# A change to a kernel

A Trainium2 kernel in raw Bass. Each change is traced through the code before it is run; then its result is given, and at the end why.

## The inputs

The reference program's inputs, by name, type and shape:

~~~text
x: float32 [8192, 128]
adj: float32 [8192, 8192]
L0_gnn_kernels: float32 [2, 128, 64]
L0_gnn_att_kernels: float32 [2, 128]
L1_gnn_W1: float32 [128, 128]
L1_gnn_b1: float32 [128]
L1_gnn_W2: float32 [128, 128]
L1_gnn_b2: float32 [128]
~~~

## The kernel

This version passes the check below. Parts that the changes do not touch are left out, as marked.

~~~python
from contextlib import ExitStack
import numpy as np
import concourse.bass as bass
from concourse import mybir
from concourse.alu_op_type import AluOpType as ALU
ACT = mybir.ActivationFunctionType
AX_X = mybir.AxisListType.X
F32 = mybir.dt.float32
F16 = mybir.dt.float16
BF16 = mybir.dt.bfloat16
U32 = mybir.dt.uint32
P = 128
N = 8192
D = 128
H = 2
F = D // H
CH = 512
NB = CH // P
NC = N // CH
MT = N // P
WT = 4
NW = MT // WT
BODY = 2 * WT
PRIME = 8
NEIGHBOURS = 4
BIG = 2.0 ** 120
BOUND = 30.0
CAP = 80.0
YSCALE = 2.0 ** 11
EPS_LN = 1e-5
EPS_D2 = 1e-10
SLOPE = 0.1
LW = 8
NLW = MT // LW
def done(n):
    return PRIME + n
def resnorm_gnn_kernel(nc, x, adj, kernels, att, w1, b1, w2, b2, out):
    adj_t = nc.dram_tensor("adj_t", (NC, P, MT, CH), BF16).ap()
    y2_rows = nc.dram_tensor("y2_rows", (N, D), F32).ap()
    with ExitStack() as kept:
        x1 = kept.enter_context(nc.sbuf_tensor("x1", [P, MT, D], F32))
        deg = kept.enter_context(nc.sbuf_tensor("deg", [P, MT], F32))
        ident = kept.enter_context(nc.sbuf_tensor("ident", [P, P], F32))
        layer0(nc, x, adj, kernels, att, adj_t, x1, deg, ident)
        layer1(nc, w1, b1, w2, b2, adj_t, y2_rows, x1, deg, ident, out)
def layer0(nc, x, adj, kernels, att, adj_t, x1, deg, ident):
    with ExitStack() as ctx:
        def sb(name, shape, dt=F32):
            return ctx.enter_context(nc.sbuf_tensor(name, shape, dt))
        t = dict(
            self_row=sb("self_row", [P, H, N]),
            e_neigh=sb("e_neigh", [P, H, MT + 2]),
            score_col=sb("score_col", [P, 2 * H, MT + 2]),
            conv=sb("conv", [P, MT, H, F + 1]),
            ones=sb("ones", [P, P]),
            big_eye=sb("big_eye", [P, P], BF16),
            zero_bf=sb("zero_bf", [P, CH], BF16),
            one_bf=sb("one_bf", [P, 2], BF16),
            x_t=sb("x_t", [P, 2, CH]),
            w=sb("w", [P, 4, H, CH]),
            flag=sb("flag", [1, 1], U32),
        )
        project(nc, x, kernels, att, x1=x1, ident=ident, **t)
        attend(nc, adj, adj_t, x1=x1, deg=deg, ident=ident, **t)
def project(nc, x, kernels, att, x1, ident, self_row, e_neigh, score_col, conv, ones, big_eye, zero_bf,
            one_bf, x_t, w, flag):
    with ExitStack() as ctx:
        def sb(name, shape, dt=F32):
            return ctx.enter_context(nc.sbuf_tensor(name, shape, dt))
        def psum(name, shape):
            return ctx.enter_context(nc.psum_tensor(name, shape, F32))
        def sem(name):
            return ctx.enter_context(nc.semaphore(name))
        kcat = sb("kcat", [P, D])
        att_row = sb("att_row", [1, H * 2 * F])
        prod = sb("prod", [P, 2, H, F])
        w4 = sb("w4", [P, 2 * H])
        w_rep = sb("w_rep", [P, H, P])
# ... lines 79 to 104 left out
        def _(sp):
            sp.dma_start(kcat[:].rearrange("p (h f) -> p h f", h=H),
                         kernels.rearrange("h d f -> d h f")).then_inc(small_loaded, 16)
            sp.dma_start(att_row[:], att.rearrange("(a h) f -> a (h f)", a=1)).then_inc(small_loaded, 16)
            for s in range(2):
                sp.dma_start(xin[:, s], x_view[s]).then_inc(x_loaded[s], 16)
            sp.dma_start(x1[:], x.rearrange("(t p) d -> p t d", p=P)).then_inc(x1_loaded, 16)
            with sp.Fori(0, NC // 2 - 1) as g:
                for s in range(2):
                    sp.wait_ge(x_turned, 2 * g + s + 1)
                    sp.dma_start(xin[:, s], x_view[2 * g + s + 2]).then_inc(x_loaded[s], 16)
            sp.wait_ge(x1_loaded, 16)
        @block.gpsimd
        def _(pool):
            nc.gpsimd.memset(ones[:], 1.0).then_inc(const_made, 1)
            nc.gpsimd.memset(ident[:], 0.0).then_inc(const_made, 1)
            pool.wait_ge(const_made, 2)
            nc.gpsimd.affine_select(out=ident[:], in_=ident[:], compare_op=ALU.not_equal, fill=1.0,
                                    base=0, pattern=[[-1, P]], channel_multiplier=1).then_inc(const_made, 1)
            nc.gpsimd.memset(big_eye[:], 0.0).then_inc(const_made, 1)
            nc.gpsimd.memset(zero_bf[:], 0.0)
            nc.gpsimd.memset(one_bf[:], 1.0)
            nc.gpsimd.memset(conv[:, :, :, F:F + 1], 1.0)
            pool.wait_ge(const_made, 4)
            nc.gpsimd.affine_select(out=big_eye[:], in_=big_eye[:], compare_op=ALU.not_equal, fill=BIG,
                                    base=0, pattern=[[-1, P]], channel_multiplier=1).then_inc(const_made, 1)
        @block.tensor
        def _(pe):
            for s in (cols_done, rows_done):
                pe.sem_inc(s, PRIME)
            pe.wait_ge(const_made, 3)
            pe.wait_ge(small_loaded, 32)
            nc.tensor.matmul(cols_ps[:, 0, 0:2 * D], ones[0:1, :], att_row[0:1, :], start=True, stop=True) \
                .then_inc(att_spread, 1)
            pe.wait_ge(w_rep_made, 1)
            def turn(s, loads):
                pe.wait_ge(x_loaded[s], loads)
                for j in range(NB):
                    ins = nc.tensor.transpose(turned[:, s, j * P:(j + 1) * P], xin[:, s, j, :], ident[:])
                ins.then_inc(x_turned, 1)
            def products(c, s):
                pe.wait_ge(xt_copied, done(c + 1))
                pe.wait_ge(conv_kept, done(c - 1))
                for j in range(NB):
                    nc.tensor.matmul(conv_ps[:, s, j * P:(j + 1) * P], x_t[:, s, j * P:(j + 1) * P],
                                     kcat[:], start=True, stop=True)
                pe.wait_ge(cols_kept, done(c - 1))
                for j in range(NB):
                    ins = nc.tensor.matmul(cols_ps[:, s, j * 2 * H:(j + 1) * 2 * H], x_t[:, s, j * P:(j + 1) * P],
                                           w4[:], start=True, stop=True)
                ins.then_inc(cols_done, 1)
                pe.wait_ge(exp_kept, done(c))
                for h in range(H):
                    ins = nc.tensor.matmul(rows_ps[:, h, :], w_rep[:, h, :], x_t[:, s, :], start=True, stop=True)
                ins.then_inc(rows_done, 1)
            turn(0, 16)
# ... lines 161 to 173 left out
        def _(act):
            for s in (exp_kept, xt_copied):
                act.sem_inc(s, PRIME)
            def copy_xt(c, s):
                act.wait_ge(x_turned, c + 1)
                act.wait_ge(rows_done, done(c - 1))
                nc.scalar.activation(x_t[:, s, :], turned[:, s, :], ACT.Copy).then_inc(xt_copied, 1)
            def keep_rows(c):
                act.wait_ge(rows_done, done(c + 1))
                nc.scalar.activation(self_row[:, :, bass.ds(c * CH, CH)], rows_ps[:], ACT.Exp) \
                    .then_inc(exp_kept, 1)
# ... lines 185 to 196 left out
        def _(dve):
            steps = [0]
            def then(ins):
                steps[0] += 1
                ins.then_inc(step_done, 1)
                dve.wait_ge(step_done, steps[0])
# ... lines 203 to 212 left out
            for h in range(H):
                ins = nc.vector.tensor_scalar(w_rep[:, h, :], ones[:], w4[:, h:h + 1], None, ALU.mult)
            ins.then_inc(w_rep_made, 1)
            with dve.Fori(0, NC // 2) as g:
                for s in range(2):
# ... lines 218 to 225 left out
                    dve.wait_ge(exp_kept, done(c + 1))
                    for k, op in enumerate((ALU.max, ALU.min)):
                        nc.vector.tensor_reduce(lim[:, k, bass.ds(c, 1)], self_row[:, :, bass.ds(c * CH, CH)],
                                                mybir.AxisListType.XY, op)
            dve.wait_ge(cols_kept, done(NC))
            nc.vector.tensor_copy(score_col[:, :, MT:MT + 2], score_col[:, :, 0:2]).then_inc(cols_kept, 1)
            dve.wait_ge(exp_kept, done(NC + 1))
            for k, op in enumerate((ALU.max, ALU.min)):
                ins = nc.vector.tensor_reduce(lim[:, k, NC:NC + 1], e_neigh[:], mybir.AxisListType.XY, op)
            then(ins)
            for k, op in enumerate((ALU.max, ALU.min)):
                ins = nc.vector.tensor_reduce(edge[:, k:k + 1], lim[:, k, :], AX_X, op)
            then(ins)
            nc.vector.tensor_scalar(edge[:, 2:3], edge[:, 0:1], float(np.exp(BOUND)), None, ALU.is_gt)
            then(nc.vector.tensor_scalar(edge[:, 3:4], edge[:, 1:2], float(np.exp(-BOUND)), None, ALU.is_lt))
            nc.vector.tensor_tensor(edge[:, 0:1], edge[:, 2:3], edge[:, 3:4], ALU.add).then_inc(edge_done, 1)
            dve.wait_ge(flag_summed, 1)
            nc.vector.tensor_scalar(flag[:], rows_ps[0:1, 0, 0:1], 0.5, None, ALU.is_gt)
def attend(nc, adj, adj_t, x1, deg, ident, self_row, e_neigh, score_col, conv, ones, big_eye, zero_bf,
           one_bf, x_t, w, flag):
    with ExitStack() as ctx:
        def sb(name, shape, dt=F32):
            return ctx.enter_context(nc.sbuf_tensor(name, shape, dt))
        def psum(name, shape):
            return ctx.enter_context(nc.psum_tensor(name, shape, F32))
        def sem(name):
            return ctx.enter_context(nc.semaphore(name))
        adj_f = sb("adj_f", [P, 2, NB, WT * P])
        adj_m1 = sb("adj_m1", [P, 2, NB, WT * P], BF16)
        at = sb("at", [P, 2, WT, CH], BF16)
        u = sb("u", [P, 4, H, CH])
        conv_win = sb("conv_win", [P, 2, WT, H, F + 1])
        rden = sb("rden", [P, H, NB])
        row_top = sb("row_top", [P, H, NB])
        acc_sb = x_t[0:F + 1]
        mask = psum("mask", [P, 2, CH])
        acc = psum("acc", [P, 2, H, CH])
        fin = psum("fin", [P, 2, CH])
        FIN = NB * (F + 1)
        DEG = CH - NB
# ... lines 266 to 268 left out
        cast_done = sem("cast_done")
        cast2_done = sem("cast2_done")
        gate = sem("gate")
        gate_dve = sem("gate_dve")
        gate_pe = sem("gate_pe")
        mask_done = sem("mask_done")
        raw_done = sem("raw_done")
        raised_done = sem("raised_done")
        u_done = sem("u_done")
        relu_done = sem("relu_done")
        exp_done = sem("exp_done")
        weight_done = sem("weight_done")
        sum_done = sem("sum_done")
        at_done = sem("at_done")
        deg_done = sem("deg_done")
        acc_copied = sem("acc_copied")
        turn_done = sem("turn_done")
        rden_done = sem("rden_done")
        fin_read = sem("fin_read")
        row_loaded = [sem("row_loaded0"), sem("row_loaded1")]
        row_cast = sem("row_cast")
        row_masked = sem("row_masked")
        row_max = sem("row_max")
        row_turned = sem("row_turned")
        col_step = sem("col_step")
# ... lines 294 to 297 left out
        GC = NW // 2
        LAST = NC * GC
        block = ctx.enter_context(nc.Block())
        @block.sync
        def _(sp):
            def find_maxima():
                with sp.Fori(0, LAST) as g:
                    for s in range(2):
                        sp.wait_ge(row_cast, done(2 * g + s - 1))
                        sp.dma_start(adj_f[:, s], adj_view[g // GC, (g % GC) * 2 + s]).then_inc(row_loaded[s], 16)
                sp.wait_ge(row_cast, done(2 * LAST))
            def weigh():
                for s in range(2):
                    sp.dma_start(adj_f[:, s], adj_view[0, s]).then_inc(adj_loaded[s], 16)
                    sp.dma_start(conv_win[:, s], conv[:, s * WT:(s + 1) * WT]).then_inc(win_loaded[s], 16)
                sp.wait_ge(cast_done, done(NB // 2))
                sp.wait_ge(cast2_done, done(NB // 2))
                sp.dma_start(adj_f[:, 0], adj_view[0, 2]).then_inc(adj_loaded[0], 16)
                with sp.Fori(0, LAST) as g:
                    for s in range(2):
                        win = 2 * g + s
                        nxt, nxt3, s3 = (g + 1) % LAST, (g + 1 + s) % LAST, (s + 1) % 2
                        sp.wait_ge(cast_done, done(NB // 2 * (win + 2)))
                        sp.wait_ge(cast2_done, done(NB // 2 * (win + 2)))
                        sp.dma_start(adj_f[:, s3], adj_view[nxt3 // GC, (nxt3 % GC) * 2 + s3]) \
                            .then_inc(adj_loaded[s3], 16)
                        sp.wait_ge(at_done, done(WT * (win + 1)))
                        sp.dma_start(adj_t[g // GC, :, bass.ds(((g % GC) * 2 + s) * WT, WT), :], at[:, s]) \
                            .then_inc(at_stored[s], 16)
                        sp.wait_ge(sum_done, done(WT * (win + 1)))
                        sp.dma_start(conv_win[:, s], conv[:, bass.ds((nxt % GC * 2 + s) * WT, WT)]) \
                            .then_inc(win_loaded[s], 16)
                for s in range(2):
                    sp.wait_ge(adj_loaded[s], 16 * (LAST + 2 - s))
                    sp.wait_ge(at_stored[s], 16 * (LAST + 1))
                    sp.wait_ge(win_loaded[s], 16 * (LAST + 1))
# ... lines 334 to 336 left out
            weigh()
        @block.gpsimd
        def _(pool):
            for s in at_stored:
                pool.sem_inc(s, 16)
            for s in (cast_done, at_done, row_cast):
                pool.sem_inc(s, PRIME)
            def find_maxima():
                with pool.Fori(0, LAST) as g:
                    for s in range(2):
                        pool.wait_ge(row_loaded[s], 16 * (g + 1))
                        pool.wait_ge(row_masked, done(WT * (2 * g + s - 1)))
                        pool.sem_inc(gate, 1)
                        nc.gpsimd.tensor_scalar(adj_m1[:, s], adj_f[:, s], 1.0, -1.0, ALU.mult, ALU.add) \
                            .then_inc(row_cast, 1)
                pool.wait_ge(row_masked, done(WT * 2 * LAST))
            def cast(s, j):
                nc.gpsimd.tensor_scalar(adj_m1[:, s, j], adj_f[:, s, j], 1.0, -1.0, ALU.mult, ALU.add) \
                    .then_inc(cast_done, 1)
            def weigh():
                for s in range(2):
                    pool.wait_ge(adj_loaded[s], 16)
                    for j in range(NB // 2):
                        cast(s, j)
                with pool.Fori(0, LAST) as g:
                    for s in range(2):
                        pool.wait_ge(at_stored[s], 16 * (g + 1))
                        pool.wait_ge(deg_done, done(WT * (2 * g + s - 1)))
                        for t in range(WT):
                            pool.wait_ge(weight_done, done((2 * g + s) * WT + t + 1))
                            pool.sem_inc(gate, 1)
                            nc.gpsimd.tensor_scalar(at[:, s, t, :], u[:, t, 0, :], 0.0, None, ALU.is_gt) \
                                .then_inc(at_done, 1)
                            if t == 0:
                                pool.wait_ge(adj_loaded[s], 16 * (g + 2))
                                pool.wait_ge(mask_done, done((2 * g + s + 1) * WT))
                                pool.sem_inc(gate, 1)
                            if t % 2 == 0:
                                cast(s, t // 2)
            beyond = pool.value_load(flag[0:1, 0:1], min_val=0, max_val=1)
            with pool.If(beyond == 1):
                find_maxima()
            weigh()
        @block.tensor
        def _(pe):
            for s in (mask_done, sum_done, deg_done, turn_done, row_masked, row_turned):
                pe.sem_inc(s, PRIME)
            def make_mask(slot, s, t):
                for j in range(NB):
                    ins = nc.tensor.matmul(mask[:, slot, j * P:(j + 1) * P], adj_m1[:, s, j, t * P:(t + 1) * P],
                                           big_eye[:], start=True, stop=True)
                return ins
            def find_maxima():
                with pe.Fori(0, NC) as c:
                    with pe.Fori(0, GC) as g:
                        for k in range(BODY):
                            unit = c * MT + g * BODY + k
                            pe.wait_ge(row_cast, done((c * GC + g) * 2 + k // WT + 1))
                            pe.wait_ge(row_max, done(unit - 1))
                            make_mask(k % 2, k // WT, k % WT).then_inc(row_masked, 1)
                    pe.wait_ge(row_max, done(MT * (c + 1)))
                    pe.wait_ge(row_kept, done(c))
                    for h in range(H):
                        for j in range(NB):
                            ins = nc.tensor.transpose(acc[:, 0, h, j * P:(j + 1) * P], w[:, 0, h, j * P:(j + 1) * P],
                                                      ident[:])
                    ins.then_inc(row_turned, 1)
                    pe.wait_ge(col_spread, c + 1)
                    for h in range(H):
                        for j in range(NB):
                            ins = nc.tensor.matmul(acc[:, 1, h, j * P:(j + 1) * P], w[:, 1, h, j * P:(j + 1) * P],
                                                   ident[:], start=True, stop=True)
                    ins.then_inc(row_spread, 1)
            def masked(unit, win, slot, s, t):
                if t == 0:
                    pe.wait_ge(cast_done, done(NB // 2 * (win + 1)))
                    pe.wait_ge(cast2_done, done(NB // 2 * (win + 1)))
                pe.wait_ge(u_done, done(unit - 1))
                make_mask(slot, s, t).then_inc(mask_done, 1)
            def begin(c):
                pe.wait_ge(acc_copied, done(c - 1))
                pe.wait_ge(fin_read, done(H * (c - 1)))
                for h in range(H):
                    nc.tensor.matmul(acc[:, bass.ds(c % 2, 1), h, :], zero_bf[:, 0:P], zero_bf[:],
                                     start=True, stop=False, skip_group_check=True)
                nc.tensor.matmul(fin[:, bass.ds(c % 2, 1), DEG:CH], zero_bf[:, 0:P], zero_bf[:, 0:NB],
                                 start=True, stop=False, skip_group_check=True)
            def body(c, g, closing):
                for k in range(BODY):
                    unit = c * MT + g * BODY + k
                    if k % WT == 0:
                        pe.wait_ge(win_loaded[k // WT], 16 * (c * GC + g + 1))
                    pe.wait_ge(weight_done, done(unit + 1))
                    for h in range(H):
                        ins = nc.tensor.matmul(acc[0:F + 1, bass.ds(c % 2, 1), h, :],
                                               conv_win[:, k // WT, k % WT, h, :], u[:, k % 4, h, :],
                                               start=False, stop=False, skip_group_check=True)
                    ins.then_inc(sum_done, 1)
                    masked(unit + WT, (c * GC + g) * 2 + k // WT + 1, k % 2, (k // WT + 1) % 2, k % WT)
                    pe.wait_ge(at_done, done(unit + 1))
                    for j in range(NB):
                        ins = nc.tensor.matmul(fin[:, bass.ds(c % 2, 1), DEG + j:DEG + j + 1],
                                               at[:, k // WT, k % WT, j * P:(j + 1) * P],
                                               one_bf[:, 0:1], start=False, stop=False, skip_group_check=True)
                    ins.then_inc(deg_done, 1)
                    if closing and k in (3, 6):
                        turn(c - 1, (k - 3) // 3)
            def turn(c, h):
                pe.wait_ge(acc_copied, done(c + 1))
                pe.wait_ge(fin_read, done(H * c + h))
                pe.sem_inc(gate_pe, 1)
                for j in range(NB):
                    ins = nc.tensor.matmul(fin[:, bass.ds(c % 2, 1), j * (F + 1):(j + 1) * (F + 1)],
                                           acc_sb[:, h, j * P:(j + 1) * P], ident[0:F + 1, 0:F + 1],
                                           start=(j == 0), stop=(j == NB - 1),
                                           skip_group_check=True)
                ins.then_inc(turn_done, 1)
            def weigh():
                for k in range(WT):
                    masked(k, 0, k % 2, 0, k)
                begin(0)
                with pe.Fori(0, GC) as g:
                    body(0, g, False)
                with pe.Fori(1, NC) as c:
                    begin(c)
                    body(c, 0, True)
                    with pe.Fori(1, GC) as g:
                        body(c, g, False)
                for h in range(H):
                    turn(NC - 1, h)
            beyond = pe.value_load(flag[0:1, 0:1], min_val=0, max_val=1)
            with pe.If(beyond == 1):
                find_maxima()
            weigh()
        @block.scalar
        def _(act):
            for s in (cast2_done, raised_done, relu_done, exp_done, acc_copied, row_kept):
                act.sem_inc(s, PRIME)
            def find_maxima():
                with act.Fori(0, NC) as c:
                    act.wait_ge(row_spread, c + 1)
                    nc.scalar.activation(self_row[:, :, bass.ds(c * CH, CH)], acc[:, 1], ACT.Copy) \
                        .then_inc(row_kept, 1)
            def raise_(unit, slot):
                act.wait_ge(raw_done, done(unit + 1))
                nc.scalar.activation(u[:, slot], u[:, slot], ACT.Exp).then_inc(raised_done, 1)
            def relu(unit, slot):
                act.wait_ge(u_done, done(unit + 1))
                nc.scalar.activation(w[:, slot], u[:, slot], ACT.Relu, bias=1.0, scale=-1.0) \
                    .then_inc(relu_done, 1)
            def exp(unit, slot):
                act.wait_ge(relu_done, done(unit + 1))
                nc.scalar.activation(w[:, slot], w[:, slot], ACT.Exp, scale=-1.0).then_inc(exp_done, 1)
            def cast(s, j):
                nc.scalar.activation(adj_m1[:, s, j], adj_f[:, s, j], ACT.Copy, bias=-1.0).then_inc(cast2_done, 1)
            def body(c, g, closing, general):
                for k in range(BODY):
                    unit = c * MT + g * BODY + k
                    if general:
                        raise_(unit + 2, (k + 2) % 4)
                    relu(unit + 1, (k + 1) % 4)
                    exp(unit, k % 4)
                    if k % WT == 1:
                        act.wait_ge(adj_loaded[k // WT], 16 * (c * GC + g + 2))
                        act.wait_ge(mask_done, done(((c * GC + g) * 2 + k // WT + 1) * WT))
                        cast(k // WT, 2)
                    if k % WT == 3:
                        cast(k // WT, 3)
                    if closing and k == 2:
                        copy_sums(c - 1)
            def copy_sums(c):
                act.wait_ge(sum_done, done(MT * (c + 1)))
                act.wait_ge(turn_done, done(H * c))
                nc.scalar.activation(acc_sb[:].rearrange("p (a h) n -> p a h n", a=1),
                                     acc[0:F + 1, bass.ds(c % 2, 1)], ACT.Copy).then_inc(acc_copied, 1)
            def weigh(general):
                for s in range(2):
                    act.wait_ge(adj_loaded[s], 16)
                    for j in range(NB // 2, NB):
                        cast(s, j)
                if general:
                    raise_(0, 0)
                    raise_(1, 1)
                relu(0, 0)
                with act.Fori(0, GC) as g:
                    body(0, g, False, general)
                with act.Fori(1, NC) as c:
                    body(c, 0, True, general)
                    with act.Fori(1, GC) as g:
                        body(c, g, False, general)
                copy_sums(NC - 1)
            beyond = act.value_load(flag[0:1, 0:1], min_val=0, max_val=1)
            with act.If(beyond == 1):
                find_maxima()
                weigh(True)
            with act.Else():
                weigh(False)
        @block.vector
        def _(dve):
            for s in (raw_done, u_done, weight_done, fin_read, row_max):
                dve.sem_inc(s, PRIME)
            def find_maxima():
                peak, spread = w[:, 0], w[:, 1]
                with dve.Fori(0, NC) as c:
                    steps = [0]
                    def then(ins):
                        steps[0] += 1
                        ins.then_inc(col_step, 1)
                        dve.wait_ge(col_step, c * 5 + steps[0])
                    cols = bass.ds(c * NB, NB)
                    then(nc.vector.memset(peak, -BIG))
                    dve.sem_inc(gate_dve, 1)
                    with dve.Fori(0, GC) as g:
                        for k in range(BODY):
                            unit = c * MT + g * BODY + k
                            dve.wait_ge(row_masked, done(unit + 1))
                            dve.wait_ge(row_max, done(unit))
                            for h in range(H):
                                ins = nc.vector.scalar_tensor_tensor(
                                    peak[:, h, :], mask[:, k % 2, :], score_col[:, H + h, bass.ds(g * BODY + k, 1)],
                                    peak[:, h, :], op0=ALU.add, op1=ALU.max)
                            ins.then_inc(row_max, 1)
                    dve.wait_ge(row_turned, done(c + 1))
                    then(nc.vector.tensor_reduce(row_top[:], acc[:, 0].rearrange("p h (j m) -> p h j m", j=NB),
                                                 AX_X, ALU.max))
                    then(nc.vector.tensor_tensor(row_top[:], row_top[:], score_col[:, 0:H, cols], ALU.add))
                    then(nc.vector.tensor_scalar(row_top[:], row_top[:], -2 * BOUND, 0.0, ALU.add, ALU.max))
                    then(nc.vector.tensor_tensor(row_top[:], score_col[:, 0:H, cols], row_top[:], ALU.subtract))
                    for h in range(H):
                        for j in range(NB):
                            ins = nc.vector.tensor_scalar(spread[:, h, j * P:(j + 1) * P], ones[:],
                                                          row_top[:, h, j:j + 1], None, ALU.mult)
                    ins.then_inc(col_spread, 1)
                    dve.wait_ge(row_kept, done(c + 1))
            def scores(unit, chunk, tile, k, general):
                slot = k % 4
                rows = self_row[:, :, bass.ds(chunk * CH, CH)]
                dve.wait_ge(mask_done, done(unit + 1))
                dve.wait_ge(at_done, done(unit - 3))
                if not general:
                    for h in range(H):
                        ins = nc.vector.scalar_tensor_tensor(
                            u[:, slot, h, :], rows[:, h, :], e_neigh[:, h, bass.ds(tile, 1)],
                            mask[:, k % 2, :], op0=ALU.mult, op1=ALU.add)
                    ins.then_inc(u_done, 1)
                    return
                for h in range(H):
                    ins = nc.vector.tensor_scalar(u[:, slot, h, :], rows[:, h, :],
                                                  score_col[:, H + h, bass.ds(tile, 1)], CAP, ALU.add, ALU.min)
                ins.then_inc(raw_done, 1)
                dve.wait_ge(raised_done, done(unit + 1))
                for h in range(H):
                    ins = nc.vector.tensor_tensor(u[:, slot, h, :], u[:, slot, h, :], mask[:, k % 2, :], ALU.add)
                ins.then_inc(u_done, 1)
            def body(c, g, closing, general):
                for k in range(BODY):
                    unit = c * MT + g * BODY + k
                    chunk = c if k < BODY - 2 else ((c * GC + g + 1) // GC) % NC
                    scores(unit + 2, chunk, g * BODY + k + 2, k + 2, general)
                    dve.wait_ge(exp_done, done(unit + 1))
                    nc.vector.tensor_tensor(u[:, k % 4], u[:, k % 4], w[:, k % 4], ALU.max) \
                        .then_inc(weight_done, 1)
                    if closing and k in (4, 7):
                        finish(c - 1, (k - 4) // 3)
            def finish(c, h):
                dve.wait_ge(turn_done, done(H * c + h + 1))
                if h == 0:
                    dve.wait_ge(deg_done, done(MT * (c + 1)))
                    nc.vector.tensor_copy(deg[:, bass.ds(c * NB, NB)].rearrange("p (a j) -> p a j", a=1),
                                          fin[:, bass.ds(c % 2, 1), DEG:CH])
                turned = fin[:, bass.ds(c % 2, 1), 0:FIN].rearrange("p a (j f) -> p (a j) f", f=F + 1)
                dve.sem_inc(gate_dve, 1)
                nc.vector.reciprocal(rden[:, h, :], turned[:, :, F]).then_inc(rden_done, 1)
                dve.wait_ge(rden_done, H * c + h + 1)
                for j in range(NB):
                    rows = x1[:, bass.ds(c * NB + j, 1), h * F:(h + 1) * F].rearrange("p a f -> p (a f)")
                    ins = nc.vector.scalar_tensor_tensor(rows, turned[:, j, 0:F], rden[:, h, j:j + 1], rows,
                                                         op0=ALU.mult, op1=ALU.add)
                ins.then_inc(fin_read, 1)
            def weigh(general):
                for k in range(2):
                    scores(k, 0, k, k, general)
                with dve.Fori(0, GC) as g:
                    body(0, g, False, general)
                with dve.Fori(1, NC) as c:
                    body(c, 0, True, general)
                    with dve.Fori(1, GC) as g:
                        body(c, g, False, general)
                for h in range(H):
                    finish(NC - 1, h)
            beyond = dve.value_load(flag[0:1, 0:1], min_val=0, max_val=1)
            with dve.If(beyond == 1):
                find_maxima()
# ... lines 630 to 632 left out
def layer1(nc, w1, b1, w2, b2, adj_t, y2_rows, x1, deg, ident, out):
    with ExitStack() as ctx:
        def sb(name, shape, dt=F32):
            return ctx.enter_context(nc.sbuf_tensor(name, shape, dt))
# ... lines 637 to 643 left out
        with nc.sbuf_tensor("z_t", [P, N], F32) as z_t, nc.sbuf_tensor("sq_parts", [P, N], BF16) as sq_parts:
            with nc.sbuf_tensor("y", [P, 2, MT, D], F16) as y:
                first_product(nc, w1, b1, adj_t, y, z_t, sq_parts, **tables)
            top_k(nc, z_t, sq_parts, **tables)
        with nc.sbuf_tensor("y2", [P, 2, MT, D], F16) as y:
            second_product(nc, w2, b2, adj_t, y2_rows, y, out, **tables)
def split_rows(nc, dve, x1, scale, y, c, hi_done, y_made):
    def tile(j):
        rows = bass.ds(c * NB + j, 1)
        return [v.rearrange("p a d -> p (a d)") for v in (x1[:, rows, :], y[:, 0, rows, :], y[:, 1, rows, :])]
# ... lines 654 to 662 left out
    ins.then_inc(y_made, 1)
def load_adj_t(nc, sp, adj_t, at, at_loaded, at_used):
    with sp.Fori(0, NC * NLW // 4) as g:
        for s in range(4):
            win = g * 4 + s
            sp.wait_ge(at_used, done(win - 3))
            sp.dma_start(at[:, s], adj_t[win // NLW, :, bass.ds((win % NLW) * LW, LW), :]) \
                .then_inc(at_loaded[s], 16)
def half_product(nc, pe, c, half, agg, at, y, at_loaded, at_used, zero, y_made=None):
    if half == 0:
        nc.tensor.matmul(agg, zero[:, 0:P], zero[:], start=True, stop=False, skip_group_check=True)
# ... lines 674 to 683 left out
def first_product(nc, w1, b1, adj_t, y, z_t, sq_parts, x1, deg, ident, mean, rstd, dinv, dinv_y, sq, **_):
    with ExitStack() as ctx:
        def sb(name, shape, dt=F32):
            return ctx.enter_context(nc.sbuf_tensor(name, shape, dt))
        def psum(name, shape):
            return ctx.enter_context(nc.psum_tensor(name, shape, F32))
        def sem(name):
            return ctx.enter_context(nc.semaphore(name))
        at = sb("at_in", [P, 4, LW, CH], BF16)
# ... lines 693 to 732 left out
        def _(sp):
            sp.dma_start(w1_sb[:], w1).then_inc(w_loaded, 16)
            sp.dma_start(b1_sb[:], b1.rearrange("(d a) -> d a", a=1)).then_inc(w_loaded, 16)
            load_adj_t(nc, sp, adj_t, at, at_loaded, at_used)
        @block.gpsimd
        def _(pool):
            nc.gpsimd.memset(eps[:], EPS_LN).then_inc(made, 1)
            nc.gpsimd.memset(zero[:], 0.0).then_inc(made, 1)
            nc.gpsimd.memset(ones[:], 1.0).then_inc(made, 1)
            nc.gpsimd.memset(sq_parts[:], 0.0).then_inc(made, 1)
        @block.tensor
        def _(pe):
# ... lines 745 to 747 left out
            pe.wait_ge(w_loaded, 32)
            def half(c, s, k, y_made=None):
                half_product(nc, pe, c, k, agg[:, s, :], at, y, at_loaded, at_used, zero, y_made)
            def finish(c):
                pe.wait_ge(agg_kept, c + 1)
                pe.wait_ge(chunk_done, done(c))
                nc.tensor.matmul(zp[:], w1_sb[:], agg_sb[:], start=True, stop=True)
                pe.wait_ge(dinv_b_done, c + 1)
                for j in range(NB):
                    ins = nc.tensor.matmul(dp[:, j * P:(j + 1) * P], dinv_b[:, j, :], ident[:],
                                           start=True, stop=True)
                ins.then_inc(z_raw_done, 1)
            def squares(c):
                pe.wait_ge(zsq_done, c + 1)
                nc.tensor.matmul(sp_row[:], ones[:], zsq[:], start=True, stop=True)
                for j in range(NB):
                    ins = nc.tensor.matmul(sp_col[:, j:j + 1], zsq[:, j * P:(j + 1) * P], ones[:, 0:1],
                                           start=True, stop=True)
                ins.then_inc(sq_done, 1)
            def chunk(c, s):
                half(c, s, 0)
                finish(c - 1)
                half(c, s, 1)
                squares(c - 1)
# ... lines 772 to 780 left out
        def _(act):
            nc.scalar.activation(dinv, deg[:], ACT.Sqrt).then_inc(root_done, 1)
            act.wait_ge(made, 4)
            act.wait_ge(moment_done, 3)
            nc.scalar.activation(rstd, moment[:, 3], ACT.Sqrt, bias=eps[:], scale=1.0 / D).then_inc(root_done, 1)
            with act.Fori(0, NC // 2) as g2:
                for s in range(2):
# ... lines 788 to 796 left out
        def _(dve):
# ... lines 798 to 806 left out
            nc.vector.tensor_tensor(diff, st[:, :, 1], st[:, :, 4], ALU.subtract)
            nc.vector.tensor_tensor(squares, st[:, :, 2], st[:, :, 5], ALU.add).then_inc(moment_done, 1)
            dve.wait_ge(moment_done, 1)
            nc.vector.tensor_scalar(mean, total, 0.5, None, ALU.mult)
            nc.vector.scalar_tensor_tensor(squared, diff, D / 4.0, diff, op0=ALU.mult, op1=ALU.mult) \
                .then_inc(moment_done, 1)
            dve.wait_ge(moment_done, 2)
            nc.vector.tensor_tensor(squares, squares, squared, ALU.add).then_inc(moment_done, 1)
            dve.wait_ge(root_done, 2)
            nc.vector.reciprocal(rstd, rstd).then_inc(inv_done, 1)
            nc.vector.reciprocal(dinv, dinv).then_inc(inv_done, 1)
            dve.wait_ge(inv_done, 2)
            nc.vector.tensor_scalar(dinv_y, dinv, YSCALE, None, ALU.mult).then_inc(inv_done, 1)
            dve.wait_ge(inv_done, 3)
            with dve.Fori(0, NC) as c:
# ... lines 822 to 830 left out
            STEPS = 8
# ... lines 832 to 835 left out
                def then(ins):
                    k[0] += 1
                    ins.then_inc(z_step, 1)
                    dve.wait_ge(z_step, c * STEPS + k[0])
# ... lines 840 to 860 left out
def top_k(nc, z_t, sq_parts, near, near_at, **_):
    GROUP = 2
    NG = NC // GROUP
    with ExitStack() as ctx:
        g_sb = ctx.enter_context(nc.sbuf_tensor("g_sb", [P, 2, N], F32))
        z_blk = ctx.enter_context(nc.sbuf_tensor("z_blk", [P, 2, P], F32))
        pick = ctx.enter_context(nc.sbuf_tensor("pick", [P, P], BF16))
        prod = ctx.enter_context(nc.psum_tensor("prod_ps", [P, 4, GROUP, CH], F32))
        made = ctx.enter_context(nc.semaphore("pick_made"))
        blk_done = ctx.enter_context(nc.semaphore("blk_done"))
        prod_done = ctx.enter_context(nc.semaphore("prod_done"))
        g_kept = ctx.enter_context(nc.semaphore("g_kept"))
        best = ctx.enter_context(nc.sbuf_tensor("best", [P, 2, 8], F32))
        best_at = ctx.enter_context(nc.sbuf_tensor("best_at", [P, 2, 8], U32))
        gate = ctx.enter_context(nc.semaphore("gate5"))
        max_done = ctx.enter_context(nc.semaphore("max_done"))
        kept_done = ctx.enter_context(nc.semaphore("kept_done"))
        at_done = ctx.enter_context(nc.semaphore("index_done"))
        block = ctx.enter_context(nc.Block())
        @block.gpsimd
        def _(pool):
            nc.gpsimd.memset(pick[:], 0.0).then_inc(made, 1)
            pool.wait_ge(made, 1)
            for q in range(3):
# ... lines 885 to 888 left out
            with pool.Fori(0, MT // 2) as g:
                for s in range(2):
                    t = g * 2 + s
                    pool.wait_ge(prod_done, done(NG * (t - 1)))
                    nc.gpsimd.tensor_copy(z_blk[:, s, :], z_t[:, bass.ds(t * P, P)]).then_inc(blk_done, 1)
        @block.tensor
        def _(pe):
# ... lines 896 to 910 left out
        def _(act):
            act.sem_inc(g_kept, PRIME)
            with act.Fori(0, MT // 2) as g:
                for s in range(2):
                    t = g * 2 + s
                    act.wait_ge(at_done, done(t - 1))
                    for q in range(NG):
                        act.wait_ge(prod_done, done(NG * t + q + 1))
                        nc.scalar.activation(g_sb[:, s, q * GROUP * CH:(q + 1) * GROUP * CH]
                                             .rearrange("p (b m) -> p b m", b=GROUP),
                                             prod[:, q % 4], ACT.Copy).then_inc(g_kept, 1)
        @block.vector
        def _(dve):
            dve.sem_inc(at_done, PRIME)
            with dve.Fori(0, MT // 2) as g:
                for s in range(2):
                    t = g * 2 + s
                    dve.wait_ge(g_kept, done(NG * (t + 1)))
                    dve.sem_inc(gate, 1)
                    nc.vector.max(best[:, s], g_sb[:, s, :]).then_inc(max_done, 1)
                    dve.wait_ge(max_done, t + 1)
                    dve.sem_inc(gate, 1)
                    nc.vector.max_index(best_at[:, s], best[:, s], g_sb[:, s, :]).then_inc(at_done, 1)
                    nc.vector.tensor_copy(near[:, bass.ds(t, 1), :].rearrange("p a k -> p (a k)"), best[:, s])
                    dve.wait_ge(at_done, done(t + 1))
                    nc.vector.tensor_copy(near_at[:, bass.ds(t, 1), :].rearrange("p a k -> p (a k)"), best_at[:, s]) \
                        .then_inc(kept_done, 1)
                    dve.wait_ge(kept_done, t + 1)
def second_product(nc, w2, b2, adj_t, y2_rows, y, out, x1, deg, ident, dinv_y, sq, dinv2, sim_sum, spare,
                   near, near_at, sim, **_):
    with ExitStack() as ctx:
        def sb(name, shape, dt=F32):
            return ctx.enter_context(nc.sbuf_tensor(name, shape, dt))
        def psum(name, shape):
            return ctx.enter_context(nc.psum_tensor(name, shape, F32))
        def sem(name):
            return ctx.enter_context(nc.semaphore(name))
        at = sb("at_in2", [P, 4, LW, CH], BF16)
# ... lines 949 to 984 left out
        gate = sem("gate3")
# ... lines 986 to 998 left out
        Y_STORES = 4
        YT = MT // Y_STORES
        block = ctx.enter_context(nc.Block())
        @block.sync
        def _(sp):
            sp.dma_start(w2_sb[:], w2).then_inc(w_loaded, 16)
            sp.dma_start(b2_row[:], b2.rearrange("(a d) -> a d", a=1)).then_inc(w_loaded, 16)
            load_adj_t(nc, sp, adj_t, at, at_loaded, at_used)
        @block.gpsimd
        def _(pool):
            nc.gpsimd.memset(zero[:], 0.0).then_inc(made, 1)
            nc.gpsimd.memset(eps[:], EPS_LN).then_inc(made, 1)
            nc.gpsimd.memset(ones_row[:], 1.0).then_inc(made, 1)
            nc.gpsimd.memset(eps_d2[:], EPS_D2).then_inc(made, 1)
            pool.sem_inc(index_kept, PRIME)
            pool.wait_ge(y_stored, 16 * Y_STORES)
# ... lines 1015 to 1029 left out
        def _(pe):
# ... lines 1031 to 1036 left out
            ins.then_inc(b2_spread, 1)
            def half(c, s, k, y_made=None):
                half_product(nc, pe, c, k, agg[:, s, :], at, y, at_loaded, at_used, zero, y_made)
            def add_near(c, s):
                pe.wait_ge(near_summed, done(c + 1))
                for j in range(NB):
                    ins = nc.tensor.matmul(agg[:, s, j * P:(j + 1) * P], near_sum[:, s, j, :], ident[:],
                                           start=False, stop=(j == NB - 1), skip_group_check=True)
                ins.then_inc(agg_done, 1)
            def times_w2(c, s):
                pe.wait_ge(agg_kept, c + 1)
                pe.wait_ge(h_done, done(c - 1))
                for j in range(NB):
                    ins = nc.tensor.matmul(op[:, s, j, :], agg_sb[:, j * P:(j + 1) * P], w2_sb[:],
                                           start=True, stop=True)
                ins.then_inc(op_done, 1)
            def chunk(c, s):
                half(c, s, 0)
                add_near(c - 1, 1 - s)
                half(c, s, 1)
                times_w2(c - 1, 1 - s)
# ... lines 1058 to 1066 left out
        def _(act):
# ... lines 1068 to 1071 left out
            act.wait_ge(d2_done, 1)
            nc.scalar.activation(sim[:], sim[:], ACT.Sqrt, bias=eps_d2[:]).then_inc(dist_done, 1)
            act.wait_ge(dist_done, 1)
            nc.scalar.activation(sim[:], sim[:], ACT.Exp, scale=-0.5).then_inc(sim_done, 1)
# ... lines 1076 to 1089 left out
            with act.Fori(0, NC // 2) as g2:
                for s in range(2):
# ... lines 1092 to 1096 left out
                    act.wait_ge(var_done, c + 1)
                    nc.scalar.activation(rs[:], mv[:, :, 1], ACT.Sqrt, bias=eps[:]).then_inc(root_done, 1)
                    act.wait_ge(h_done, done(c + 1))
                    act.dma_start(out_view[c], h[:, s]).then_inc(stored[s], 16)
# ... lines 1101 to 1103 left out
        def _(dve):
# ... lines 1105 to 1109 left out
            dve.wait_ge(sim_step, 1)
            nc.vector.tensor_scalar(sim[:], sim[:], 0.0, None, ALU.max).then_inc(d2_done, 1)
            dve.wait_ge(sim_done, 1)
            nc.vector.tensor_reduce(spare, sim[:].rearrange("p k t -> p t k"), AX_X, ALU.add).then_inc(sim_step, 1)
            dve.wait_ge(sim_step, 2)
            nc.vector.tensor_tensor(sim_sum, spare, deg[:], ALU.add).then_inc(sim_step, 1)
            dve.wait_ge(root2_done, 1)
            nc.vector.reciprocal(dinv2, dinv2).then_inc(sim_step, 1)
            dve.wait_ge(sim_step, 4)
            nc.vector.tensor_scalar(sim[:], sim[:], YSCALE, None, ALU.mult)
            nc.vector.tensor_scalar(dinv_y, dinv2, YSCALE, None, ALU.mult).then_inc(sim_step, 1)
            dve.wait_ge(sim_step, 5)
            with dve.Fori(0, NC) as c:
# ... lines 1123 to 1144 left out
            def layernorm(c, s, uses):
                rows = x1[:, bass.ds(c * NB, NB), :]
                nc.vector.tensor_tensor(rows, rows, b2_all[:], ALU.add).then_inc(b2_added, 1)
                dve.wait_ge(b2_added, c + 1)
                dve.wait_ge(op_done, done(c + 1))
# ... lines 1150 to 1182 left out
_INS = ["x", "adj", "L0_gnn_kernels", "L0_gnn_att_kernels", "L1_gnn_W1", "L1_gnn_b1", "L1_gnn_W2", "L1_gnn_b2"]
def kernel(**inputs):
# ... lines 1185 to 1190 left out
    for name in _INS:
        a = _np.ascontiguousarray(inputs[name])
        arrays[f"in_{name}_dram"] = a
        args.append(nc.dram_tensor(f"in_{name}_dram", a.shape, _mybir.dt.from_np(a.dtype), kind="ExternalInput").ap())
    res = nc.dram_tensor("out_dram", (8192, 128), _mybir.dt.float32, kind="ExternalOutput").ap()
# ... lines 1196 to 1199 left out
~~~

## The check

Each version is built for the chip and then run in the instruction-level simulator with its race detector on. The run must end, and the outputs must be finite and agree with the reference within bounds. A version can fail by a data race, a semaphore race, a deadlock, NaN or inf, wrong values, a read of memory that it has not written, or a refusal by the build. The simulator fills memory that was never written with NaN and refuses most reads of bytes that still belong to an earlier tile.

## Change 1, to the kernel above

~~~diff
--- before.py
+++ after.py
@@ -20,6 +20,7 @@
 MT = N // P
 WT = 4
 NW = MT // WT
+HELPED = 1
 BODY = 2 * WT
 PRIME = 8
 NEIGHBOURS = 4
@@ -278,6 +279,7 @@
         relu_done = sem("relu_done")
         exp_done = sem("exp_done")
         weight_done = sem("weight_done")
+        helped_done = sem("helped_done")
         sum_done = sem("sum_done")
         at_done = sem("at_done")
         deg_done = sem("deg_done")
@@ -363,16 +365,21 @@
                         pool.wait_ge(at_stored[s], 16 * (g + 1))
                         pool.wait_ge(deg_done, done(WT * (2 * g + s - 1)))
                         for t in range(WT):
-                            pool.wait_ge(weight_done, done((2 * g + s) * WT + t + 1))
+                            pool.wait_ge(u_done, done((2 * g + s) * WT + t + 1))
                             pool.sem_inc(gate, 1)
-                            nc.gpsimd.tensor_scalar(at[:, s, t, :], u[:, t, 0, :], 0.0, None, ALU.is_gt) \
+                            nc.gpsimd.tensor_scalar(at[:, s, t, :], u[:, t, 0, :], -1.0, None, ALU.is_gt) \
                                 .then_inc(at_done, 1)
-                            if t == 0:
+                            if t == HELPED:
+                                pool.wait_ge(exp_done, done((2 * g + s) * WT + t + 1))
+                                pool.sem_inc(gate, 1)
+                                nc.gpsimd.tensor_tensor(u[:, t, 1], u[:, t, 1], w[:, t, 1], ALU.max) \
+                                    .then_inc(helped_done, 1)
+                            if t == 2:
                                 pool.wait_ge(adj_loaded[s], 16 * (g + 2))
                                 pool.wait_ge(mask_done, done((2 * g + s + 1) * WT))
                                 pool.sem_inc(gate, 1)
-                            if t % 2 == 0:
-                                cast(s, t // 2)
+                            if t >= 2:
+                                cast(s, t - 2)
             beyond = pool.value_load(flag[0:1, 0:1], min_val=0, max_val=1)
             with pool.If(beyond == 1):
                 find_maxima()
@@ -428,6 +435,8 @@
                         pe.wait_ge(win_loaded[k // WT], 16 * (c * GC + g + 1))
                     pe.wait_ge(weight_done, done(unit + 1))
                     for h in range(H):
+                        if h == 1 and k % WT == HELPED:
+                            pe.wait_ge(helped_done, (c * GC + g) * 2 + k // WT + 1)
                         ins = nc.tensor.matmul(acc[0:F + 1, bass.ds(c % 2, 1), h, :],
                                                conv_win[:, k // WT, k % WT, h, :], u[:, k % 4, h, :],
                                                start=False, stop=False, skip_group_check=True)
@@ -494,9 +503,9 @@
                     unit = c * MT + g * BODY + k
                     if general:
                         raise_(unit + 2, (k + 2) % 4)
-                    relu(unit + 1, (k + 1) % 4)
+                    relu(unit, k % 4)
                     exp(unit, k % 4)
-                    if k % WT == 1:
+                    if k % WT == 2:
                         act.wait_ge(adj_loaded[k // WT], 16 * (c * GC + g + 2))
                         act.wait_ge(mask_done, done(((c * GC + g) * 2 + k // WT + 1) * WT))
                         cast(k // WT, 2)
@@ -517,7 +526,6 @@
                 if general:
                     raise_(0, 0)
                     raise_(1, 1)
-                relu(0, 0)
                 with act.Fori(0, GC) as g:
                     body(0, g, False, general)
                 with act.Fori(1, NC) as c:
@@ -572,7 +580,6 @@
                 slot = k % 4
                 rows = self_row[:, :, bass.ds(chunk * CH, CH)]
                 dve.wait_ge(mask_done, done(unit + 1))
-                dve.wait_ge(at_done, done(unit - 3))
                 if not general:
                     for h in range(H):
                         ins = nc.vector.scalar_tensor_tensor(
@@ -594,7 +601,9 @@
                     chunk = c if k < BODY - 2 else ((c * GC + g + 1) // GC) % NC
                     scores(unit + 2, chunk, g * BODY + k + 2, k + 2, general)
                     dve.wait_ge(exp_done, done(unit + 1))
-                    nc.vector.tensor_tensor(u[:, k % 4], u[:, k % 4], w[:, k % 4], ALU.max) \
+                    dve.wait_ge(at_done, done(unit + 1))
+                    heads = slice(0, 1 if k % WT == HELPED else H)
+                    nc.vector.tensor_tensor(u[:, k % 4, heads], u[:, k % 4, heads], w[:, k % 4, heads], ALU.max) \
                         .then_inc(weight_done, 1)
                     if closing and k in (4, 7):
                         finish(c - 1, (k - 4) // 3)
~~~

### Trace

1. The hunks in order.
 - The constant `HELPED = 1` is added.
 - The semaphore `helped_done` is added, with no priming.
 - Pool `weigh`: `at` is made after `u_done` instead of `weight_done`, with threshold -1.0. At t == 1 a `tensor_tensor` max runs on `u[:, t, 1]` and `w[:, t, 1]`. The casts move from t = 0, 2 to t = 2, 3.
 - PE: a `helped_done` wait precedes the h == 1 matmul for k % 4 == 1.
 - ACT: `relu(unit)` replaces `relu(unit + 1)`, the cast moves from k % 4 == 1 to 2, and the first `relu(0, 0)` goes.
 - DVE: `at_done(unit - 3)` leaves `scores`. `at_done(unit + 1)` joins the max, which covers head 0 only when k % 4 == 1.

2. Values of `at`. At `u_done`, u is product + mask. The mask is 0 for an edge and -2^120 (about -1.3e36) otherwise. An edge gives u >= 0, above -1. A non-edge gives at most exp(80) = 5.5e34 minus 1.3e36, which is negative and huge. The old test on max(u, exp(-relu(1-u))) > 0 gave 1 and 0 for the same cases, since exp(-BIG) is 0. `at` is unchanged in both modes.

3. Could the DVE max overwrite u head 0 before Pool reads it? DVE now waits `at_done, done(unit + 1)`, and Pool's increment sits on the reading instruction. For unit 0 the value is 9 = PRIME + 1. It also waits `exp_done(unit + 1)`, and `exp` waits `relu_done`, so ACT's read of u is over. Ordered.

4. Pool's helped max, unit 1: it waits `u_done` 10, then `exp_done` 10. Head 1 of u was written by the DVE op that carries `u_done`. Head 1 of w was written by ACT exp(1), and the relu read finished before it. DVE's max for unit 1 has `heads = slice(0, 1)`, so bytes are disjoint. Operands are SBUF fp32, [P, 512] each, so Pool's ban on PSUM is not touched. Pool's own `at` read is of head 0 only. Each Q7 core serves its own 16 partitions, so no cross-core dependency appears either.

5. Does PE read head 1 of slot 1 after Pool's write? The h == 1 matmul waits `helped_done >= (c*GC+g)*2 + k//WT + 1`. Unit 1 needs 1 and unit 5 needs 2. At c = 1, g = 0, k = 1, GC = 8, the window is 16 and the need is 17. Pool increments once per window, 256 in all, and the last wait is (15*8+7)*2+1+1 = 256. Only Pool increments it, so no other increment can meet the wait.

6. The removed wait: `scores(unit)` overwrites the slot of unit-4. Its readers after `u_done` are Pool at, ACT relu, the maxes and the PE sum.
 - Take unit 4, issued in DVE body 2 after weight(1). DVE weight(0) already waited `at_done(1)` and `exp_done(1)`, covering Pool at(0) and relu(0).
 - The sum: `mask_done, done(5)` comes from masked(4), issued in PE body 0 after both sum matmuls. The Trainium skill's TensorE page says matmuls start and complete in program order.
 - Take unit 5 for the helped slot: `mask_done(6)` comes from masked(5) in PE body 1, behind the `helped_done` wait, so Pool's read and write are over.
 - The same relation holds at unit 1024 and 1025, the two scored beyond the end.

7. Is w overwritten too soon? ACT relu(5) writes slot 1 after `u_done(6)`. That follows scores(5), which waited `mask_done(6)`, which follows `helped_done` and `weight_done(2)`. Both readers of w slot 1 are finished.

8. ACT counting. Body unit n does relu then exp, and exp waits `relu_done(n + 1)`: n+1 relus by then, so dropping `relu(0, 0)` is matched. In general mode `raise_(unit + 2)` waits DVE's raw op of scores(unit + 2), which follows weight(unit - 1). That weight needs exp(unit - 1), already issued on ACT, and at(unit - 1), which needs only `u_done(unit)` plus older work. No cycle there.

9. Casts. Primed casts cover windows 0 and 1 (4 on each engine). Pool window W then casts window W+2 at t = 2, 3 after `adj_loaded[s] >= 16*(g+2)` and `mask_done(4*(W+1))`.
 - W = 0: window 2 is loaded before SP's loop and masks 0..3 are primed. The overwrite of `adj_m1[:, 0]` is ordered.
 - W = 2: load 48 on slot 0 comes from SP iteration 1, which waits `cast_done` 6 (casts of Pool window 0) after `sum_done(4)`. Both are behind units 8 to 10.
 - PE masked at unit 4 waits `cast_done` 6, made by Pool at units 2 and 3, which need no PE work of unit 4.
 - ACT's casts at k % 4 == 2 and 3 give the same per-window totals. Cast 3 follows cast 2 and its waits on the same engine.
 - The last window 255 waits `adj_loaded[1]` 16*129, equal to one initial load plus LAST = 128.

10. Does the new `at_done` wait on DVE close a loop? Weight(4W) needs at(4W), hence `at_stored` of window W-2 and `deg_done(4*(W-1))`. The store needs at(4W-5) and SP's loads, which need older casts and sums. The degree matmul of unit 4W-5 needs weights DVE has already issued. Weight(4W+2) needs Pool past the helped max, which waits exp(4W+1), independent of DVE's max of that unit. Weight(4W+3) needs Pool's cast at t = 2, whose masks come from PE body 4W-1. At that body masked(4W+3) waits `u_done(4W+2)`, scored at DVE body 4W-1 before its weight. All dependencies point backward.

11. Closing bodies. ACT at k = 2 casts first and then `copy_sums(c - 1)`, which needs sums up to MT*c and old turns. PE turn 0 at k = 3 needs that copy and at(unit 3). DVE finish at k = 4 waits the turn, having issued weights 0..4. Turn 1 at k = 6 has masked(10) waiting scores(8), issued at DVE k = 6, before finish at k = 7. No cycle.

12. Names and space: `w`, `exp_done`, `u_done` are in `attend`'s scope. No buffer grows, and one semaphore is added. The left-out lines among the declarations in `attend` are view and semaphore declarations by position, and nothing here hangs on them.

13. Weighing: values are equal, counts agree, and every dropped wait has a substitute. The riskiest new access is Pool's in-place max on `u[:, t, 1]`. It is closed forward by `pe.wait_ge(helped_done, ...)` and for slot reuse by `dve.wait_ge(mask_done, done(unit + 1))`. The forecast is a pass.

Verdict before the run: it passes the check (chance of passing: 88 in 100).

### Result

The version was refused by the build.

~~~text
AssertionError: tensor_tensor on nc.gpsimd: max with in0 dt.float32, in1 dt.float32 and out dt.float32 has no Pool-engine datapath: with a floating-point out the Pool engine runs only pow, or add, subtract and mult on floating-point inputs (neuron-cc: NCC_IBIR766 "the Pool engine only supports pow/add/subtract/mult for float TensorTensor", or NCC_IXCG966 / NCC_IXCG083 when in0 is a 32- or 64-bit integer); use nc.vector.tensor_tensor
  line 65, in layer0: attend(nc, adj, adj_t, x1=x1, deg=deg, ident=ident, **t)
  line 340, in attend: @block.gpsimd
  line 386, in _: weigh()
  line 375, in weigh: nc.gpsimd.tensor_tensor(u[:, t, 1], u[:, t, 1], w[:, t, 1], ALU.max) \
~~~

## Trying a fix

The message says that Pool has no float `tensor_tensor` max: with a floating-point output it runs only pow, or add, subtract and mult. The added line `nc.gpsimd.tensor_tensor(u[:, t, 1], u[:, t, 1], w[:, t, 1], ALU.max)` asks for it on float32 operands. A repair must give the same value on Pool without that form. Since `w` is exp(-relu(1 - u)), it is 1 where u >= 1 and at least u elsewhere, so max(u, w) equals max(u - 1, 0) + w. Masked entries give 0 + 0. A `tensor_scalar` followed by an add supplies this; a wait on a new semaphore orders the two. Moving the max back to DVE would also build, but would undo the change's purpose. No other printed Pool instruction uses a tensor-tensor max.

~~~diff
--- before.py
+++ after.py
@@ -281,4 +281,5 @@
         weight_done = sem("weight_done")
         helped_done = sem("helped_done")
+        helped_step = sem("helped_step")
         sum_done = sem("sum_done")
         at_done = sem("at_done")
@@ -373,5 +374,9 @@
                                 pool.wait_ge(exp_done, done((2 * g + s) * WT + t + 1))
                                 pool.sem_inc(gate, 1)
-                                nc.gpsimd.tensor_tensor(u[:, t, 1], u[:, t, 1], w[:, t, 1], ALU.max) \
+                                nc.gpsimd.tensor_scalar(u[:, t, 1], u[:, t, 1], -1.0, 0.0, ALU.add, ALU.max) \
+                                    .then_inc(helped_step, 1)
+                                pool.wait_ge(helped_step, 2 * g + s + 1)
+                                pool.sem_inc(gate, 1)
+                                nc.gpsimd.tensor_tensor(u[:, t, 1], u[:, t, 1], w[:, t, 1], ALU.add) \
                                     .then_inc(helped_done, 1)
                             if t == 2:
~~~

The remaining `tensor_tensor` is an add, which the message allows. `helped_step` rises once per window, from 1 to 256, only on Pool, and each wait names exactly that count. Both writes stay behind `exp_done` and before `helped_done`, so the readers' order is unchanged. Rounding of (u - 1) + 1 is about one unit in the last place. The main risk is that the build also refuses max inside Pool's `tensor_scalar`, or that a fault hidden so far shows; a pass is more likely. Chance of passing: 76 in 100.

The patched version passed the check.

The pass confirms that the build accepts `ALU.max` inside Pool's `tensor_scalar` and a float32 add in `tensor_tensor`, and that the values stay within bounds. The patched version was not run on a chip. The patch cures the fault for the check and keeps head 1 of the helped slot on Pool, at the price of one more Pool instruction and wait per window. No run tested the `helped_step` wait alone.

## Why change 1 failed

What decides is the pair of operation and dtype that an engine offers, and the rule comes from the message. `u` and `w` take the default `dt=F32`, so the float rule applies to them. Before the change this max stood only on `nc.vector`, and the printed Pool arithmetic was `tensor_scalar` with mult and add or with `ALU.is_gt`. No order of events plays a part.

On a chip. The build refuses this version, so no program exists and nothing reaches a chip.

The trace in hindsight. Step 4 went wrong. It states "Operands are SBUF fp32, [P, 512] each, so Pool's ban on PSUM is not touched" and goes on to which bytes and cores are involved. It tested the memory and the partitions, and assumed that the operation itself exists on Pool for fp32.

The printed code gave reason to ask. The old max was one `nc.vector.tensor_tensor`, and the change moves part of it to another engine with the same `ALU.max`. No printed Pool instruction of the kernel before the change is a `tensor_tensor` at all.

The Trainium skill's GPSIMD page sends elementwise add, mul and max to VectorE and gives speed as the reason. That row advises against the move; the refusal rests on the rule in the message.

Step 13 then ranked that same instruction as the riskiest access, but only for its ordering. Two deciding steps hold when recounted: step 5 with 256 windows for `helped_done`, and step 9 with 129 loads behind the last `adj_loaded[1]` wait. The patched version keeps both counts.

To carry over. When a change moves an elementwise instruction from `nc.vector` to `nc.gpsimd`, check the pair of ALU operation and dtype as well as the memory: a floating-point `tensor_tensor` on Pool is limited to pow, add, subtract and mult.
